# A change to a kernel

A Trainium2 kernel in raw Bass. Each change is traced through the code before it is run; then its result is given, and at the end why.

## The inputs

From the reference program:

~~~python
kernel_name = 'mk_conv_attn_hybrid_d2_conv_nchw128_r4_3943ef'
~~~

The reference program's inputs, by name, type and shape:

~~~text
x: float32 [16, 32, 16, 16]
L0_conv_weight_comp: float32 [32, 169]
L0_conv_kpe: float32 [1, 1, 51, 51]
L1_attn_Wq: float32 [32, 32]
L1_attn_bq: float32 [32]
L1_attn_Wk: float32 [32, 32]
L1_attn_bk: float32 [32]
L1_attn_Wv: float32 [32, 32]
L1_attn_bv: float32 [32]
L1_attn_Wo: float32 [32, 32]
L1_attn_bo: float32 [32]
L1_attn_Ws: float32 [32, 1]
L1_attn_bs: float32 [1]
L1_ffn_ffn_w1: float32 [33, 19, 32, 128]
L1_ffn_ffn_b1: float32 [33, 19, 128]
L1_ffn_ffn_w2: float32 [33, 19, 128, 32]
L1_ffn_ffn_b2: float32 [33, 19, 32]
L1_ffn_wq: float32 [33, 19, 32, 32]
L1_ffn_wk: float32 [33, 19, 32, 32]
L1_ffn_wv: float32 [33, 19, 32, 32]
L1_ffn_wo: float32 [33, 19, 32, 32]
L1_ffn_attn_mask: bool [33, 19]
L1_ffn_ffn_mask: bool [33, 19]
~~~

## The kernel

This version passes the check below. Parts that the changes do not touch are left out, as marked.

~~~python
import numpy as np
import concourse.bass as bass
from concourse import mybir
from contextlib import ExitStack
F32 = mybir.dt.float32
BF16 = mybir.dt.bfloat16
I32 = mybir.dt.int32
U32 = mybir.dt.uint32
U8 = mybir.dt.uint8
U16 = mybir.dt.uint16
ALU = mybir.AluOpType
ACT = mybir.ActivationFunctionType
AX = mybir.AxisListType
P = 128
B, C, HW = 16, 32, 16
S = HW * HW
NH = S // P
NG = B * C // P
GB = B // NG
KS = 51
R = KS // 2
YH = P // HW
# ... lines 23 to 29 left out
NOPS, NSTEPS, HID = 19, 33, 128
# ... lines 31 to 56 left out
    same = (rows[:, None] // 32 == rows[None, :] // 32) & (rows[:, None] % B == rows[None, :] % B)
# ... lines 58 to 76 left out
def build(nc, d):
    with ExitStack() as ctx:
        def sb(name, shape, dt=F32):
            return ctx.enter_context(nc.sbuf_tensor(name, shape, dt))
        def sem(name):
            return ctx.enter_context(nc.semaphore(name))
        constf = sb("constf", [P, NG * C + NG * B + P + NSTEPS + NOPS])
        ident = sb("ident", [P, P])[:, :]
        at = [0]
# ... lines 86 to 100 left out
        eps = sb("eps", [P, 1])
# ... lines 102 to 122 left out
        table = sb("table", [1, 1])
# ... lines 124 to 126 left out
        kt = sb("kt", [P, NG, S])
# ... lines 128 to 135 left out
        hT = sb("hT", [P, NG, S])
        outT = sb("outT", [P, NG, S])
        qT = sb("qT", [P, NG, S])
        v = sb("v", [P, NH, B, C])
        relu = big[:, 0:GB * NG * S].rearrange("p (q g s) -> p q g s", q=GB, g=NG)
        probT = [big[:, (GB * NG + NH * i) * S:(GB * NG + NH * (i + 1)) * S].rearrange("p (h s) -> p h s", h=NH)
                 for i in range(B)]
        NSH = 8
        sh = [sb(f"shifted{i}", [P, NH, S]) for i in range(NSH)]
        nmax = sb("nmax", [P, B, NH])
        sinv = sb("sinv", [P, NG, S])
        yn = sb("yn", [P, NG, S])
# ... lines 148 to 152 left out
        wvl, wor, bvc = wl2[:, 0:GB * C], wl2[:, GB * C:GB * C + C], wl2[:, GB * C + C:GB * C + C + 1]
        bqs = sb("bqs", [P, 1])
        bdq = sb("bdq", [P, NG * C])
        bdk = sb("bdk", [P, NG * C])
        bdv = sb("bdv", [P, NG * C])
# ... lines 158 to 164 stand in the diff
        diff = sb("diff", [B, S])
        dsum = sb("dsum", [C, C])
# ... lines 167 to 171 left out
        masks8 = sb("masks8", [NOPS, 2, NSTEPS], U8)
        maskf = sb("maskf", [NOPS, 2, NSTEPS])
# ... lines 174 to 178 left out
        tab = sb("tab", [1, NOPS * (NSTEPS + 1)], I32)
        row = sb("row", [1, C])
# ... lines 181 to 191 left out
        psum = ctx.enter_context(nc.psum_tensor("bank", [P, 8 * 512], F32))
        bank = [psum[:, i * 512:(i + 1) * 512] for i in range(8)]
        s_xrev, s_xin, s_id, s_cf, s_mask, s_wx0, s_wx, s_kx, s_wl1, s_wl2, s_tabl = (sem(n) for n in (
            "reversed_x_loaded", "x_loaded", "identity_loaded", "constf_loaded", "mask_loaded", "first_filter_weights_loaded", "filter_weights_loaded", "kpe_loaded",
            "attn_weights_loaded", "attn_value_weights_loaded", "step_masks_loaded"))
        s_gather, s_chosen, s_spread = sem("gather_loaded"), sem("chosen_loaded"), sem("spread_loaded")
        s_tabi, s_tabmove = sem("step_table_ready"), sem("step_table_moved")
        s_wA, s_wF, s_out = sem("step_attn_weights_loaded"), sem("step_ffn_weights_loaded"), sem("out_stored")
        s_dve = sem("dve_chain")
        s_zero = sem("pool_constants_written")
        s_filtD, s_filtP = sem("filter_rows_by_dve"), sem("filter_rows_by_pool")
        s_toep, s_toepA, s_toepD = sem("toeplitz_in_psum"), sem("toeplitz_copied_by_act"), sem("toeplitz_copied_by_dve")
        s_mean, s_xc, s_sq, s_vh, s_vhs, s_vp, s_std, s_rstd = (sem(n) for n in (
            "mean_in_psum", "x_centred", "x_squared", "half_vars_in_psum", "half_vars_copied", "vars_in_psum",
            "deviation_ready", "rstd_ready"))
# ... lines 207 to 214 stand in the diff
            "first_groups_normed", "last_groups_normed", "first_token0_in_psum"))
# ... lines 216 to 221 stand in the diff
        s_h0, s_h0r, s_rowc = sem("token0_hidden_in_psum"), sem("token0_hidden_ready"), sem("token0_copied")
        s_fin = sem("out_ready")
        s_seen2 = sem("loads_seen_by_pool")
        block = ctx.enter_context(nc.Block())
        def wait(eng, s, base, k):
            if type(base) is int and base + k <= 0:
                return
            eng.wait_ge(s, base + k)
        RING = 2
        NPAIR = B // 2
        YBANKS = (6, 7)
        NT = NE // 4
        TBANK = [(0, 1, 5, 7, 6)[n % 5] for n in range(3 * NT)] + [(0, 1, 5, 7)[n % 4] for n in range(NT)]
        STATS = 4
# ... lines 236 to 256 stand in the diff
        K_CNT = K_V + NG
        K_RES = K_CNT + 1
        K_ATT = K_RES + NH
        STATIC = CONVT + PRE + RESY
        assert K_ATT + NG == len(STATIC)
        LATT = LPRE + ATTY
# ... lines 263 to 272 stand in the diff
            return sum(o == who for o in owners)
        class Tasks:
            def __init__(self, owners, at=0, a=0, d=0, y0=len(LPRE)):
                self.owners, self.at, self.a, self.d, self.y0 = owners, at, a, d, y0
            def bank(self, k):
                return bank[YBANKS[(k - self.y0) % 2] if k >= self.y0 else 8 - RING + k % RING]
            def fill_wait(self, pe, k):
                if k >= RING:
                    who = self.owners[k - RING]
                    n = count(who, self.owners[:k - RING + 1])
                    wait(pe, s_da if who == "A" else s_dd, self.a if who == "A" else self.d, n)
                elif k == 0:
                    wait(pe, s_da, self.a, 0)
                    wait(pe, s_dd, self.d, 0)
            def filled(self, eng, k):
                wait(eng, s_task, self.at, k + 1)
            def drained(self, eng, k):
                wait(eng, s_da, self.a, count("A", self.owners[:k]))
                wait(eng, s_dd, self.d, count("D", self.owners[:k]))
        st = Tasks(STATIC, y0=K_ATT)
        def rep(ap, n):
            p, m = ap.shape
            return ap.unsqueeze(1).broadcast_to([p, n, m])
# ... lines 296 to 376 left out
        def attention_pool(pool, masked, between, reg_att=None):
            for b in range(B):
                if masked:
                    pool.wait_ge(s_nm, b + 1)
                else:
                    att = pool.snap(reg_att) + 1
                    pool.wait_ge(s_nm, att)
                    pool.reg_alu(reg_att, reg_att, 1, ALU.add)
                for ih in range(NH):
                    last = nc.gpsimd.tensor_scalar(sh[b % NSH][:, ih, :], sh[b % NSH][:, ih, :], -1.0 if masked else 1.0,
                                                   nmax[:, b, ih:ih + 1], ALU.mult, ALU.add)
                last.then_inc(s_sh, 1)
                between(b)
        @block.gpsimd
        def _(pool):
            nc.gpsimd.memset(ones256[:, :], 1.0 / S).then_inc(s_zero, 1)
            nc.gpsimd.memset(eps[:, :], 1e-5).then_inc(s_zero, 1)
# ... lines 394 to 399 left out
                filter_rows(ck, pool, nc.gpsimd.tensor_tensor, s_filtP)
            pool.wait_ge(s_id, 16)
# ... lines 402 to 420 stand in the diff
                pool.alloc_register("pool_" + n) for n in ("code", "op", "step", "kind", "round"))
            pool.reg_mov(reg_r, 1)
            pool.wait_ge(s_tabmove, 32)
            pool.wait_ge(s_op, 1)
            pool.reg_load(reg_op, opi[0:1, 0:1])
            op = pool.snap(reg_op, min_val=0, max_val=NOPS - 1)
            pool.reg_load(reg_code, tab[0:1, bass.ds(op * (NSTEPS + 1) + NSTEPS, 1)])
# ... lines 428 to 452 left out
        def product_pe(pe, t, k, lhsT, rhs, cols):
            t.fill_wait(pe, k)
            pe.matmul(t.bank(k)[:, 0:cols], lhsT, rhs, start=True, stop=True).then_inc(s_task, 1)
        def transposed_pe(pe, k, src, h):
            st.fill_wait(pe, k)
            for g in range(NG):
                mm = pe.transpose(st.bank(k)[:, g * P:(g + 1) * P], flat(src[:, h, g * GB:(g + 1) * GB, :]), ident)
# ... lines 460 to 463 left out
        def score_pe(pe, b, h, keys):
            g, rows, at_row = strip(b)
            mm = pe.matmul(bank[b % 4][:, h * S:(h + 1) * S], qT[rows, g, h * P:(h + 1) * P], keys[rows, g, :],
                           start=True, stop=True, tile_position=at_row)
            if h == NH - 1:
                mm.then_inc(s_S, 1)
        def scores_pe(pe, bs, keys):
            for h in range(NH):
                for b in bs:
                    score_pe(pe, b, h, keys)
        def turn_pe(pe, base, b):
            wait(pe, s_sh, base, b + 1)
            if b >= 2:
                wait(pe, s_P, base, b - 1)
            for jh in range(NH):
                for ih in range(NH):
                    mm = pe.transpose(bank[4 + b % 2][:, jh * S + ih * P:jh * S + (ih + 1) * P],
                                      sh[b % NSH][:, ih, jh * P:(jh + 1) * P], ident)
# ... lines 482 to 521 stand in the diff
                for h in range(NH + 1):
                    if h:
                        pe.wait_ge(s_lnc, NH * n + h)
                    spare(SPAREB, SPARE)
            def spare(into, n):
                for i in range(n):
                    pe.matmul(into, ident[:, 0:P // 2].bitcast(BF16), constf[:, 0:2 * P].bitcast(BF16), start=True, stop=True)
# ... lines 529 to 531 left out
            def toeplitz(ck):
                for i in range(NT):
# ... lines 534 to 539 left out
                    if TBANK[n] in TBANK[:n]:
                        last = max(m for m in range(n) if TBANK[m] == TBANK[n])
                        pe.wait_ge(s_toepA if TOEP[last] == "A" else s_toepD, count(TOEP[last], TOEP[:last + 1]))
                    for u in range(4):
                        a0 = 4 * i + 3 - u
                        mm = pe.transpose(bank[TBANK[n]][:, u * P:(u + 1) * P], flat(filt[:, ck, a0:a0 + YH, :]), ident)
                    mm.then_inc(s_toep, 1)
            def convolve(j):
# ... lines 548 to 552 left out
                for cg in (2 * j, 2 * j + 1):
                    for hi in range(NH):
                        for q in range(GB):
# ... lines 556 to 560 left out
                            mm = pe.matmul(bank[CBANK[cg]][q * 32:q * 32 + rows, (cg % 2) * S:(cg % 2 + 1) * S], left,
                                           flat(toep[:, c, (1 - hi) * YH:(3 - hi) * YH, :]), start=(hi == 0), stop=(hi == 1),
                                           tile_position=(0, q * 32))
                mm.then_inc(s_conv, 1)
            def to_tokens(j):
                for who, s in (("A", s_convA), ("D", s_convD)):
                    wait(pe, s, 0, count(who, CDRAIN[:2 * j + 2]))
                for h in range(NH):
                    for cg in (2 * j, 2 * j + 1):
                        mm = pe.transpose(psum[:, TOKENS[h] * 512 + cg * P:TOKENS[h] * 512 + (cg + 1) * P],
# ... lines 571 to 576 left out
            for h in range(NH):
                mm = pe.matmul(bank[STATS], ones256[:, :], flat(xrev[:, h, :, :]), start=(h == 0), stop=(h == NH - 1))
# ... lines 579 to 583 left out
            for cg in range(CG):
                mm = pe.matmul(bank[STATS][:, cg:cg + 1], flat(sqc[:, cg * GB:(cg + 1) * GB, :, :]), ones256[:, 0:1],
                               start=True, stop=True)
            mm.then_inc(s_vh, 1)
# ... lines 588 to 597 left out
            to_tokens(2)
            to_tokens(3)
# ... lines 600 to 610 stand in the diff
                transposed_pe(pe, K_PRE + h, xh, h)
            spare(bank[0], 3)
            pe.wait_ge(s_bd, 1)
            st.drained(pe, K_CUR)
            st.fill_wait(pe, K_CUR)
            for g in range(NG):
                mm = pe.matmul(st.bank(K_CUR)[0:B, 0:S], wsb[:, g, :], xt[:, g, :], start=(g == 0), stop=(g == NG - 1))
            mm.then_inc(s_task, 1)
# ... lines 619 to 622 left out
            pe.wait_ge(s_bdv, 1)
# ... lines 624 to 639 left out
            def before_spikes():
                scores_pe(pe, (0, 1, 2, 3), kt)
                spare(bank[5], 22)
                pe.wait_ge(s_spk, 1)
                st.fill_wait(pe, K_CNT)
                pe.matmul(st.bank(K_CNT)[:, 0:S], onesb[:, :], spk[:, :], start=True, stop=True).then_inc(s_task, 1)
                for h in range(NH):
                    transposed_pe(pe, K_RES + h, tok, h)
                spare(bank[5], 6)
# ... lines 649 to 666 stand in the diff
                                   start=(k == 0), stop=(k == NV - 1))
                mm.then_inc(s_rv, 1)
            def scale(g):
                if g == NG - 1:
                    pe.wait_ge(s_ri2, 1)
# ... lines 672 to 692 stand in the diff
            scale(2)
            spare(bank[1], 3)
            scale(3)
            def weight_products(into=PBANK):
                pe.reg_alu(reg_next, reg_code, 2, ALU.bitwise_and)
                with pe.If(pe.snap(reg_next) != 0):
# ... lines 699 to 701 left out
                    for i in range(2):
                        pe.matmul(bank[into[i]][:, 0:P], wa[:, i * GB * C:(i + 1) * GB * C],
                                  rep(wa[:, (2 * GB + i) * C:(2 * GB + i + 1) * C], NG), start=True, stop=True).then_inc(s_wp, 1)
            weight_products(FIRSTP)
            with pe.While(lambda: pe.snap(reg_code) < NONE):
# ... lines 707 to 725 left out
                def outputs(t, k, ns):
                    for i, n in enumerate(ns):
                        for q in range(GB):
                            mm = pe.matmul(bank[ZBANK[n]][q * C:(q + 1) * C, 0:S], w2s, relu[:, q, n, :],
                                           start=True, stop=True, tile_position=(0, q * C))
                        mm.then_inc(s_task, 1)
                def token0(kind):
                    pe.matmul(TOKEN0[kind][:, 0:1], w1r[0:C, :], hT[0:C, 0, 0:1], start=True, stop=True,
                              tile_position=(0, 0)).then_inc(s_h0, 1)
                def token0_row(kind):
                    ffns = pe.snap(reg_ffns)
                    pe.wait_ge(s_h0r, ffns)
                    pe.matmul(TOKEN0[kind][0:1, C:2 * C], h0[:, 0:1], w2s, start=True, stop=False)
                    pe.matmul(TOKEN0[kind][0:1, C:2 * C], b2s, ident[:, 0:C], start=False, stop=True).then_inc(s_row, 1)
                    pe.reg_alu(reg_ffns, reg_ffns, 1, ALU.add)
                with pe.If(kind == 1):
                    t = Tasks(FF, pe.snap(reg_task), pe.snap(reg_da), pe.snap(reg_dd))
                    pe.wait_ge(s_hlo, 2)
# ... lines 744 to 758 stand in the diff
                pe.reg_alu(reg_step, reg_code, 2, ALU.logical_shift_right)
# ... lines 760 to 762 left out
                with pe.If(kind >= 2):
                    att = pe.snap(reg_att)
                    t = Tasks(LATT, pe.snap(reg_task), pe.snap(reg_da), pe.snap(reg_dd))
                    wp = pe.snap(reg_wp)
# ... lines 767 to 799 stand in the diff
                    k = K_HF + 2 * GB
# ... lines 801 to 817 stand in the diff
                    pe.wait_ge(s_dd, dd)
                    pe.matmul(TOKEN0[2][0:1, C:2 * C], hT[:, 0, 0:1], ident[:, 0:C], start=True, stop=True).then_inc(s_row, 1)
                    next_step(pe, b, reg_r, reg_op, reg_code)
                    weight_products()
        def attention_act(act, base, masked, meanwhile=(), between=None):
            if masked:
                for h in range(NH):
                    st.filled(act, K_RES + h)
                    nc.scalar.activation(outT[:, :, h * P:(h + 1) * P], st.bank(K_RES + h)[:, :].rearrange("p (g s) -> p g s", g=NG),
                                         ACT.Identity, bias=bor).then_inc(s_da, 1)
            def copy_scores(b):
                wait(act, s_S, base, b + 1)
                if b >= NSH:
                    wait(act, s_T, base, b - NSH + 1)
                nc.scalar.activation(flat(sh[b % NSH]), bank[b % 4][:, :], ACT.Copy).then_inc(s_cp, 1)
            if not masked:
                for b in range(4):
# ... lines 835 to 849 stand in the diff
            act.dma_start(flat(kx[:, :, :]), d["kx"]).then_inc(s_kx, 16)
            def ln_act():
# ... lines 852 to 854 left out
                for h in range(NH):
                    hb = slice(h * B, (h + 1) * B)
                    act.wait_ge(s_lnv, h + 1)
                    nc.scalar.activation(dev[:, hb], var[:, hb], ACT.Sqrt, bias=eps[:, :], scale=1.0 / C).then_inc(s_lnd, 1)
            def copy_toep(ck):
                for n in range(ck * NT, (ck + 1) * NT):
                    if TOEP[n] == "A":
                        act.wait_ge(s_toep, n + 1)
                        dst, src = toep_block(n)
# ... lines 864 to 882 left out
            nc.scalar.activation(stdv[:, :], bank[STATS][:, CG:2 * CG], ACT.Sqrt, bias=eps[:, :]).then_inc(s_std, 1)
# ... lines 884 to 888 left out
            def copy(t, k, dst, src):
# ... lines 890 to 897 stand in the diff
            act.wait_ge(s_wl1, 16)
            st.filled(act, K_CUR)
            nc.scalar.activation(cur[:, :], st.bank(K_CUR)[0:B, 0:S], ACT.Identity, bias=bsr[0:B, :]).then_inc(s_da, 1)
            act.wait_ge(s_bd, 1)
            for g in range(NG):
                k = K_Q + g
                st.filled(act, k)
                nc.scalar.activation(qT[:, g, :], st.bank(k)[:, 0:S], ACT.Identity, bias=bqs[:, :], scale=SCALE).then_inc(s_da, 1)
            for g in range(NG):
                k = K_Q + NG + g
                st.filled(act, k)
                nc.scalar.activation(kt[:, g, :], st.bank(k)[:, 0:S], ACT.Identity, bias=bkr).then_inc(s_da, 1)
            def copy_values(t, k, g):
                t.filled(act, k)
                nc.scalar.activation(v[:, :, g * GB:(g + 1) * GB, :].rearrange("p h b c -> p h (b c)"),
                                     t.bank(k)[:, 0:S].rearrange("p (h n) -> p h n", h=NH), ACT.Copy).then_inc(s_da, 1)
# ... lines 914 to 917 left out
            def squared(g):
                act.wait_ge(s_rc, g + 1)
                done = nc.scalar.activation(sqT[:, g, :], bank[CENTREB[g]][:, 0:S], ACT.Square)
                if g >= 2:
                    cp = nc.scalar.activation(hT[:, g, :], bank[CENTREB[g]][:, 0:S], ACT.Copy)
                    if CENTREB[g] == VARB[g]:
                        done = cp
                done.then_inc(s_rq, 1)
            def deviation(g):
                act.wait_ge(s_rv, g + 1)
                nc.scalar.activation(devg[:, g, :], bank[VARB[g]][0:C, 0:C], ACT.Sqrt, bias=eps[0:C, :],
                                     scale=1.0 / C).then_inc(s_rd, 1)
            reg_att, reg_task = act.alloc_register("act_att"), act.alloc_register("act_task")
            act.reg_mov(reg_att, B)
            act.reg_mov(reg_task, len(STATIC))
            reg_ffns = act.alloc_register("act_ffns")
            act.reg_mov(reg_ffns, 1)
            reg_code, reg_op, reg_step, reg_kind, reg_r = (
# ... lines 936 to 953 stand in the diff
                act.reg_alu(reg_kind, reg_code, 3, ALU.bitwise_and)
                b = act.snap(reg_step, min_val=0, max_val=NSTEPS - 1)
                kind = act.snap(reg_kind)
                r = act.snap(reg_r)
                def token0(r, kind):
                    act.wait_ge(s_w1z, r)
                    ffns = act.snap(reg_ffns)
                    act.wait_ge(s_h0, ffns)
                    nc.scalar.activation(h0[:, :], TOKEN0[kind][:, 0:1], ACT.Relu, bias=b1s).then_inc(s_h0r, 1)
                    act.reg_alu(reg_ffns, reg_ffns, 1, ALU.add)
# ... lines 964 to 985 left out
                with act.If(kind >= 2):
                    att = act.snap(reg_att)
                    t = Tasks(LATT, act.snap(reg_task))
                    def queries(g):
                        t.filled(act, g)
# ... lines 991 to 997 stand in the diff
                with act.If(kind == 3):
                    b = act.snap(reg_step, min_val=0, max_val=NSTEPS - 1)
# ... lines 1000 to 1011 left out
        def _(dve):
            chain = {"base": 0, "n": 0}
            def link(ins):
                chain["n"] += 1
                ins.then_inc(s_dve, 1)
                dve.wait_ge(s_dve, chain["base"] + chain["n"])
            def copy_toep(ck):
                for n in range(ck * NT, (ck + 1) * NT):
                    if TOEP[n] == "D":
                        dve.wait_ge(s_toep, n + 1)
                        dst, src = toep_block(n)
# ... lines 1023 to 1067 left out
            def argmax_op(values):
                link(nc.vector.tensor_reduce(top[:, :], values, AX.X, ALU.max))
                link(nc.vector.scalar_tensor_tensor(hit[:, :], values, top[:, :], rank, ALU.is_ge, ALU.mult))
                link(nc.vector.tensor_reduce(top[:, :], hit[:, :], AX.X, ALU.max))
                nc.vector.tensor_scalar(opi[:, :], top[:, :], -1.0, float(NOPS), ALU.mult, ALU.add).then_inc(s_op, 1)
# ... lines 1073 to 1138 left out
            wait(dve, s_dd, 0, count("D", STATIC[:K_CNT + 1]))
            nc.vector.tensor_tensor(negm[:, :, :], maskc[:, :, :], rep(spm[:, :], NH), ALU.add).then_inc(s_negm, 1)
            dve.wait_ge(s_negm, 1)
            def row_max(base, b, masked):
                if masked:
                    scores = bank[b % 4]
                    wait(dve, s_S, base, b + 1)
                    if b >= NSH:
                        wait(dve, s_T, base, b - NSH + 1)
                    for ih in range(NH):
                        m = nc.vector.tensor_tensor_reduce(sh[b % NSH][:, ih, :], scores[:, ih * S:(ih + 1) * S],
                                                           negm[:, ih, :], -1.0, -FLOOR, ALU.add, ALU.min, nmax[:, b, ih:ih + 1])
                else:
# ... lines 1152 to 1173 stand in the diff
                dve.wait_ge(s_rd, g + 1)
                nc.vector.reciprocal(invg[:, g, :], devg[:, g, :]).then_inc(s_ri1, 1)
                if g == NG - 1:
                    dve.wait_ge(s_ri1, g + 1)
                    placed(nc.vector, g).then_inc(s_ri2, 1)
            def normed(g):
# ... lines 1180 to 1190 stand in the diff
            dve.wait_ge(s_tabmove, 32)
            dve.wait_ge(s_op, 1)
            dve.reg_load(reg_op, opi[0:1, 0:1])
            masked_output(3)
            for g in range(2):
                dve.wait_ge(s_rq, g + 1)
                nc.vector.tensor_copy(hT[:, g, :], bank[CENTREB[g]][:, 0:S])
# ... lines 1198 to 1209 left out
            dve.reg_mov(reg_att, B)
            reg_wp, reg_ffa, reg_ffd = (dve.alloc_register("dve_" + n) for n in ("weight_products", "ffn_act", "ffn_dve"))
            dve.reg_mov(reg_wp, 0)
            dve.reg_mov(reg_ffa, count("A", STATIC))
            dve.reg_mov(reg_ffd, count("D", STATIC))
            dve.reg_mov(reg_task, len(STATIC))
            dve.reg_mov(reg_da, count("A", STATIC))
# ... lines 1217 to 1222 stand in the diff
                    r = dve.snap(reg_r)
                    ffa, ffd = dve.snap(reg_ffa), dve.snap(reg_ffd)
                    dve.wait_ge(s_da, ffa)
                    dve.wait_ge(s_dd, ffd)
# ... lines 1227 to 1245 left out
            with dve.While(lambda: dve.snap(reg_code) < NONE):
# ... lines 1247 to 1294 left out
                with dve.If(kind >= 2):
                    att = dve.snap(reg_att)
# ... lines 1297 to 1316 stand in the diff
                    finish(t, K_HF + 2 * GB + 2)
                    count_tasks(LATTF, True)
                    dve.reg_alu(reg_ffa, reg_da, 0, ALU.add)
                    dve.reg_alu(reg_ffd, reg_dd, 0, ALU.add)
                    place_next()
                with dve.If(kind == 2):
# ... lines 1323 to 1330 stand in the diff
                    with dve.If(dve.snap(reg_code) >= NONE):
                        dd = dve.snap(reg_dd)
                        dve.wait_ge(s_dd, dd)
# ... lines 1334 to 1354 left out
    columns = _np.array([[group_of(HW - 1 - k) for k in line] for line in shifts])
    kper = g["L0_conv_kpe"][0, 0, :, ::-1]
    at = {n: g["L1_attn_" + n] for n in ("Wq", "Wk", "Wv", "Wo", "Ws", "bq", "bk", "bv", "bo", "bs")}
# ... lines 1358 to 1382 left out
~~~

## The check

Each version is built for the chip and then run in the instruction-level simulator with its race detector on. The run must end, and the outputs must be finite and agree with the reference within bounds. A version can fail by a data race, a semaphore race, a deadlock, NaN or inf, wrong values, a read of memory that it has not written, or a refusal by the build. The simulator fills memory that was never written with NaN and refuses most reads of bytes that still belong to an earlier tile.

## Change 1, to the kernel above

~~~diff
--- before.py
+++ after.py
@@ -158,7 +158,6 @@
         bda = sb("bda", [P, NG * C])
         wsb = sb("wsb", [P, NG, B])
         wvo = sb("wvo", [P, P])
-        bvo = sb("bvo", [P, C])
         cur = sb("cur", [B, S])
         mem = sb("mem", [B, S])
         dec = [sb(f"dec{i}", [B, S + 1]) for i in range(2)]
@@ -207,8 +206,8 @@
         s_conv, s_convA, s_convD = sem("conv_in_psum"), sem("conv_scaled_by_act"), sem("conv_scaled_by_dve")
         s_lnc, s_lns, s_lnv, s_lnd, s_ln = (sem(n) for n in (
             "half_centred", "half_squared", "variance_ready", "ln_deviation_ready", "half_normed"))
-        s_bd, s_bdv, s_spk, s_negm, s_vb = (sem(n) for n in (
-            "block_weights_ready", "value_weights_ready", "spikes_ready", "mask_ready", "v_bias_added"))
+        s_bd, s_bdv, s_spk, s_negm = (sem(n) for n in (
+            "block_weights_ready", "value_weights_ready", "spikes_ready", "mask_ready"))
         s_cen, s_rc, s_rq, s_rv, s_rd, s_ri1, s_ri2, s_ri3, s_rb, s_hlo, s_hhi, s_row0 = (sem(n) for n in (
             "centring_matrix_ready", "group_centred_in_psum", "group_squared", "group_variance_in_psum", "group_deviation_ready",
             "group_deviation_inverted", "last_group_scale_placed", "group_scale_placed", "group_scale_in_psum",
@@ -216,6 +215,7 @@
         s_task, s_da, s_dd = sem("task_in_psum"), sem("task_drained_by_act"), sem("task_drained_by_dve")
         s_S, s_nm, s_cp, s_sh, s_T, s_P = (sem(n) for n in (
             "scores_in_psum", "row_max_ready", "scores_copied", "scores_shifted", "shiftedT_in_psum", "exponentials_ready"))
+        s_sums = sem("last_groups_sums_in_psum")
         s_resP, s_resD = sem("residual_added_by_pool"), sem("residual_added_by_dve")
         s_w1z, s_row, s_op, s_seen, s_wp, s_bd2 = sem("ffn_weights_placed"), sem("token0_in_psum"), sem("op_ready"), sem("op_seen_by_pool"), sem(
             "step_weight_products_in_psum"), sem("step_block_weights_ready")
@@ -236,21 +236,21 @@
         CBANK = (2, 2, 3, 3, 2, 3, 0, 1)
         CDRAIN = "AADDADAD"
         TOKENS = (4, 6)
-        WVO = (bank[2], bank[3])
+        WVO = bank[2]
         SPAREB = bank[0]
         WARM = 20
         TOEP = "AADADA" + "ADAADA" + "ADADAD" + "ADADAD"
         CONVT = "DD"
-        PRE = "A" + "A" + "AD" + "A" + "AAAA" + "AAAA" + "AAAA" + "D" + "AA"
+        PRE = "A" + "AD" + "A" + "AAAA" + "AAAA" + "AAAA" + "D" + "AA"
         ATTY = "DDDD"
         RESY = "DDDD"
         CENTREB = (1, 2, 3, 6)
         VARB = (0, 4, 5, 7)
-        LPRE = "AAAA" + "ADAD"
+        LPRE = "AADD" + "ADAD"
         FF = "ADAD" + "ADAD" + "AAAD"
         K_CONVT = 0
         K_WVO = K_CONVT + len(CONVT)
-        K_PRE = K_WVO + 2
+        K_PRE = K_WVO + 1
         K_CUR = K_PRE + NH
         K_Q = K_CUR + 1
         K_V = K_Q + 2 * NG
@@ -263,10 +263,11 @@
         SPARE = 7
         LATTF = LATT + "AAAA" + "ADAD" + "AAAD"
         K_HF = len(LATT)
-        HBANK = ((0, 1, 2, 3), (6, 5, 7, 4))
-        TOKEN0 = {1: bank[4], 2: bank[4], 3: bank[3]}
-        FIRST0 = bank[0]
-        ZBANK = (0, 1, 0, 1)
+        HBANK = ((4, 1, 2, 3), (6, 5, 7, 0))
+        SUMBANK = {NG - 2: 0, NG - 1: 5}
+        TOKEN0 = {1: bank[0], 2: bank[4], 3: bank[3]}
+        FIRST0 = bank[6]
+        ZBANK = (4, 1, 5, 0)
         PBANK = (2, 3)
         FIRSTP = (1, 2)
         def count(who, owners):
@@ -402,19 +403,16 @@
             wait(pool, s_da, 0, count("A", STATIC[:K_PRE]))
             pool.wait_ge(s_cf, 16)
             nc.gpsimd.tensor_tensor(bdv[:, :], wvo[:, :], blk, ALU.mult).then_inc(s_bdv, 1)
-            for g in range(NG):
-                wait(pool, s_da, 0, count("A", STATIC[:K_V + g + 1]))
-                for h in range(NH):
-                    vg = v[:, h, g * GB:(g + 1) * GB, :]
-                    nc.gpsimd.tensor_tensor(vg, vg, rep(bvo[:, :], GB), ALU.add).then_inc(s_vb, 1)
             def residual(g):
                 wait(pool, s_dd, 0, count("D", STATIC[:K_ATT + g + 1]))
                 wait(pool, s_da, 0, count("A", STATIC[:K_ATT]))
                 nc.gpsimd.tensor_tensor(outT[:, g, :], outT[:, g, :], yn[:, g, :], ALU.add).then_inc(s_resP, 1)
             def residuals(b):
-                if b >= 12 and (b - 12) % 3 == 0:
-                    residual((b - 12) // 3)
+                if b == 2 * GB + 3:
+                    residual(0)
             attention_pool(pool, True, residuals)
+            residual(1)
+            residual(2)
             reg_att = pool.alloc_register("pool_att")
             pool.reg_mov(reg_att, B)
             reg_code, reg_op, reg_step, reg_kind, reg_r = (
@@ -482,40 +480,80 @@
             mm.then_inc(s_T, 1)
         def weigh_pe(pe, base, t, k0, g):
             t.drained(pe, k0 + max(g - 1, 0))
-            if t is st and g == 0:
-                pe.wait_ge(s_vb, NG * NH)
             wait(pe, s_P, base, GB * (g + 1))
-            out = bank[YBANKS[g % 2]]
             for jh in range(NH):
                 for q in range(GB):
                     b = g * GB + q
-                    pe.matmul(out[q * C:(q + 1) * C, 0:S], v[:, jh, b, :], probT[b][:, jh, :],
-                              start=(jh == 0), stop=(jh == NH - 1), tile_position=(0, q * C))
+                    mm = pe.matmul(bank[YBANKS[g % 2]][q * C:(q + 1) * C, 0:S], v[:, jh, b, :], probT[b][:, jh, :],
+                                   start=(jh == 0), stop=(jh == NH - 1), tile_position=(0, q * C))
+            if g in SUMBANK:
+                mm.then_inc(s_task, 1)
+        def sums_pe(pe, base, t, g):
+            wait(pe, s_P, base, GB * (g + 1))
+            out = bank[SUMBANK.get(g, YBANKS[g % 2])]
             if t is st:
                 pe.matmul(out[:, S:2 * S], onesq[:, :], tiny[:, :], start=True, stop=False)
             for jh in range(NH):
                 for q in range(GB):
                     mm = pe.matmul(out[q * C:(q + 1) * C, S:2 * S], onesc[:, :], probT[g * GB + q][:, jh, :],
                                    start=t is not st and jh == 0, stop=(jh == NH - 1), tile_position=(0, q * C))
-            mm.then_inc(s_task, 1)
-        def attention_pe(pe, base, t, k0, keys, ahead, masked, between):
+            if g in SUMBANK:
+                mm.then_inc(s_sums, B // 2)
+            else:
+                mm.then_inc(s_task, 1)
+        def next_scores_pe(pe, base, keys, masked, g):
+            wait(pe, s_nm if masked else s_cp, base, GB * g - (0 if masked else B))
+            scores_pe(pe, range(GB * g, GB * (g + 1)), keys)
+        def masked_attention_pe(pe, t, k0, keys, ahead, token0):
             ahead()
-            for g in range(NG):
-                if g or masked:
-                    turn_pe(pe, base, GB * g)
-                if g and not (masked and g == 1):
-                    turn_pe(pe, base, GB * g + 1)
+            turn_pe(pe, 0, 0)
+            next_scores_pe(pe, 0, keys, True, 1)
+            for b in (1, 2, 3, 4):
+                turn_pe(pe, 0, b)
+            next_scores_pe(pe, 0, keys, True, 2)
+            turn_pe(pe, 0, 5)
+            turn_pe(pe, 0, 6)
+            weigh_pe(pe, 0, t, k0, 0)
+            sums_pe(pe, 0, t, 0)
+            turn_pe(pe, 0, 7)
+            turn_pe(pe, 0, 8)
+            next_scores_pe(pe, 0, keys, True, 3)
+            turn_pe(pe, 0, 9)
+            turn_pe(pe, 0, 10)
+            weigh_pe(pe, 0, t, k0, 1)
+            turn_pe(pe, 0, 11)
+            turn_pe(pe, 0, 12)
+            token0()
+            sums_pe(pe, 0, t, 1)
+            turn_pe(pe, 0, 13)
+            turn_pe(pe, 0, 14)
+            sums_pe(pe, 0, t, 2)
+            turn_pe(pe, 0, 15)
+            pe.wait_ge(s_op, 1)
+            weigh_pe(pe, 0, t, k0, 2)
+            sums_pe(pe, 0, t, 3)
+            weigh_pe(pe, 0, t, k0, 3)
+        def step_attention_pe(pe, base, t, k0, keys, token0):
+            turn_pe(pe, base, 2)
+            turn_pe(pe, base, 3)
+            for g in range(1, NG):
+                turn_pe(pe, base, GB * g)
+                turn_pe(pe, base, GB * g + 1)
                 if g + 1 < NG:
-                    wait(pe, s_nm if masked else s_cp, base, GB * (g + 1) - (0 if masked else B))
-                    scores_pe(pe, range(GB * (g + 1), GB * (g + 2)), keys)
-                    if masked and g < 2:
-                        turn_pe(pe, base, GB * g + 1)
-                    if g:
-                        weigh_pe(pe, base, t, k0, g - 1)
-                else:
-                    between()
-                turn_pe(pe, base, GB * g + 2)
-                turn_pe(pe, base, GB * g + 3)
+                    next_scores_pe(pe, base, keys, False, g + 1)
+                    turn_pe(pe, base, GB * g + 2)
+                    turn_pe(pe, base, GB * g + 3)
+                    weigh_pe(pe, base, t, k0, g - 1)
+                    if g == NG - 2:
+                        token0()
+                    sums_pe(pe, base, t, g - 1)
+        def step_attention_end_pe(pe, base, t, k0):
+            sums_pe(pe, base, t, NG - 2)
+            turn_pe(pe, base, B - 2)
+            turn_pe(pe, base, B - 1)
+            weigh_pe(pe, base, t, k0, NG - 2)
+            sums_pe(pe, base, t, NG - 1)
+            weigh_pe(pe, base, t, k0, NG - 1)
         @block.tensor
         def _(pe):
             def keep_clock(n):
@@ -600,11 +638,13 @@
             def values(t, k, src, g, w):
                 t.fill_wait(pe, k)
                 for h in range(NH):
-                    mm = pe.matmul(t.bank(k)[:, h * P:(h + 1) * P], src[:, g, h * P:(h + 1) * P], w, start=True, stop=True)
+                    out = t.bank(k)[:, h * P:(h + 1) * P]
+                    mm = pe.matmul(out, src[:, g, h * P:(h + 1) * P], w, start=True, stop=t is not st)
+                    if t is st:
+                        mm = pe.matmul(out, bvc.broadcast_to([C, P]), rep(wor, GB), start=False, stop=True)
                 mm.then_inc(s_task, 1)
             pe.wait_ge(s_wl2, 16)
-            pe.matmul(WVO[0][:, 0:P], wvl, rep(wor, NG), start=True, stop=True).then_inc(s_task, 1)
-            pe.matmul(WVO[1][:, 0:C], bvc.broadcast_to([C, P]), wor, start=True, stop=True).then_inc(s_task, 1)
+            pe.matmul(WVO[:, 0:P], wvl, rep(wor, NG), start=True, stop=True).then_inc(s_task, 1)
             keep_clock(0)
             for h in range(NH):
                 pe.wait_ge(s_ln, h + 1)
@@ -649,18 +689,18 @@
             def first_token0():
                 pe.wait_ge(s_resP, 1)
                 pe.wait_ge(s_cen, 1)
-                pe.wait_ge(s_nm, B)
                 pe.matmul(FIRST0[0:1, C:2 * C], outT[:, 0, 0:1], centre[:, 0:C], start=True, stop=True).then_inc(s_row0, 1)
-            attention_pe(pe, 0, st, K_ATT, kt, before_spikes, True, lambda: None)
-            first_token0()
-            weigh_pe(pe, 0, st, K_ATT, NG - 2)
+            masked_attention_pe(pe, st, K_ATT, kt, before_spikes, first_token0)
             def centred(g):
-                if g < 2:
+                if g < NG - 1:
                     pe.wait_ge(s_resP, g + 1)
                 else:
-                    pe.wait_ge(s_resD, g - 1)
+                    pe.wait_ge(s_resD, 1)
                 pe.matmul(bank[CENTREB[g]][:, 0:S], centre[:, :], outT[:, g, :], start=True, stop=True).then_inc(s_rc, 1)
             def variance(g):
+                for last, b in SUMBANK.items():
+                    if b == VARB[g]:
+                        wait(pe, s_dd, 0, count("D", STATIC[:K_ATT + last + 1]))
                 pe.wait_ge(s_rq, g + 1)
                 for k in range(NV):
                     mm = pe.matmul(bank[VARB[g]][0:C, 0:C], gather[:, k, :], sqT[:, g, k * C:(k + 1) * C],
@@ -672,21 +712,18 @@
                 else:
                     pe.wait_ge(s_ri3, g + 1)
                 pe.matmul(bank[VARB[g]][:, S:2 * S], spread[:, :], invs[:, g, :], start=True, stop=True).then_inc(s_rb, 1)
-            centred(0)
-            centred(1)
-            weigh_pe(pe, 0, st, K_ATT, NG - 1)
-            pe.wait_ge(s_op, 1)
             pe.reg_load(reg_op, opi[0:1, 0:1])
             pe.wait_ge(s_gather, 16)
             pe.wait_ge(s_spread, 16)
-            variance(0)
-            variance(1)
+            centred(0)
+            centred(1)
             op = pe.snap(reg_op, min_val=0, max_val=NOPS - 1)
             pe.reg_load(reg_code, tab[0:1, bass.ds(op * (NSTEPS + 1) + NSTEPS, 1)])
             centred(2)
+            variance(0)
+            variance(1)
+            centred(3)
             variance(2)
-            spare(bank[6], 3)
-            centred(3)
             scale(0)
             variance(3)
             scale(1)
@@ -744,15 +781,16 @@
                     wait(pe, s_da, t.a, -1)
                     pe.wait_ge(s_w1z, r)
                     token0(1)
+                    spare(bank[6], 2)
+                    token0_row(1)
                     hidden(r, 0, False)
-                    token0_row(1)
                     pe.wait_ge(s_hhi, 2)
                     t.drained(pe, 0)
                     hidden(r, 1, False)
                     next_step(pe, b, reg_r, reg_op, reg_code)
                     t.drained(pe, GB)
                     outputs(t, 2 * GB, (0, 1))
-                    t.drained(pe, 2 * GB + 2)
+                    t.drained(pe, 2 * GB)
                     outputs(t, 2 * GB + 2, (2, 3))
                     weight_products()
                     count_tasks(FF, False)
@@ -767,33 +805,34 @@
                     wait(pe, s_bd2, wp, 2)
                     pe.wait_ge(s_hlo, 2)
                     pe.wait_ge(s_hhi, 2)
-                    def ahead():
-                        product_pe(pe, t, 0, bda[:, :], hT[:, 0, :], S)
-                        product_pe(pe, t, 1, bda[:, :], hT[:, 1, :], S)
-                        t.drained(pe, 1)
-                        scores_pe(pe, (0, 1, 2, 3), hT)
-                        product_pe(pe, t, 2, bda[:, :], hT[:, 2, :], S)
-                        product_pe(pe, t, 3, bda[:, :], hT[:, 3, :], S)
-                        for g in range(NG - 1):
-                            values(t, NG + g, hT, g, bdv[:, :])
-                        turn_pe(pe, att, 0)
-                        turn_pe(pe, att, 1)
-                        values(t, 2 * NG - 1, hT, NG - 1, bdv[:, :])
+                    wait(pe, s_da, t.a, -1)
+                    for g in range(2):
+                        pe.matmul(t.bank(g)[:, 0:S], bda[:, :], hT[:, g, :], start=True, stop=True).then_inc(s_task, 1)
+                    t.drained(pe, 1)
+                    scores_pe(pe, (0, 1, 2, 3), hT)
+                    product_pe(pe, t, 2, bda[:, :], hT[:, 2, :], S)
+                    product_pe(pe, t, 3, bda[:, :], hT[:, 3, :], S)
+                    values(t, NG, hT, 0, bdv[:, :])
+                    values(t, NG + 1, hT, 1, bdv[:, :])
+                    next_scores_pe(pe, att, hT, False, 1)
+                    values(t, NG + 2, hT, 2, bdv[:, :])
+                    turn_pe(pe, att, 0)
+                    turn_pe(pe, att, 1)
+                    values(t, NG + 3, hT, 3, bdv[:, :])
                     def first_hidden():
                         pe.wait_ge(s_w1z, r)
+                        pe.wait_ge(s_cp, att)
                         t.drained(pe, len(LPRE) + 1)
                         token0(3)
-                    attention_pe(pe, att, t, len(LPRE), hT, ahead, False, first_hidden)
+                    step_attention_pe(pe, att, t, len(LPRE), hT, first_hidden)
                 with pe.If(kind == 3):
                     b = pe.snap(reg_step, min_val=0, max_val=NSTEPS - 1)
                     t = Tasks(LATTF, pe.snap(reg_task), pe.snap(reg_da), pe.snap(reg_dd))
                     att = pe.snap(reg_att)
                     token0_row(3)
-                    weigh_pe(pe, att, t, len(LPRE), NG - 2)
-                    weigh_pe(pe, att, t, len(LPRE), NG - 1)
+                    step_attention_end_pe(pe, att, t, len(LPRE))
                     t.drained(pe, len(LPRE) + 2)
                     hidden(r, 0, True)
-                    spare(bank[5], 4)
                     next_step(pe, b, reg_r, reg_op, reg_code)
                     t.drained(pe, K_HF)
                     hidden(r, 1, True)
@@ -801,17 +840,15 @@
                     t.drained(pe, K_HF + GB)
                     outputs(t, k, (0, 1))
                     weight_products()
-                    t.drained(pe, k + 2)
+                    t.drained(pe, k)
                     outputs(t, k + 2, (2, 3))
-                    spare(bank[6], 4)
                     count_tasks(LATTF, True)
                 with pe.If(kind == 2):
                     b = pe.snap(reg_step, min_val=0, max_val=NSTEPS - 1)
                     att = pe.snap(reg_att)
                     t = Tasks(LATT, pe.snap(reg_task), pe.snap(reg_da), pe.snap(reg_dd))
                     pe.reg_alu(reg_ffns, reg_ffns, 1, ALU.add)
-                    weigh_pe(pe, att, t, len(LPRE), NG - 2)
-                    weigh_pe(pe, att, t, len(LPRE), NG - 1)
+                    step_attention_end_pe(pe, att, t, len(LPRE))
                     count_tasks(LATT, True)
                     da, dd = pe.snap(reg_da), pe.snap(reg_dd)
                     pe.wait_ge(s_da, da)
@@ -835,15 +872,16 @@
                     copy_scores(b)
                     if b < len(meanwhile):
                         meanwhile[b]()
-                for m in meanwhile[4:]:
-                    m()
+                copy_scores(4)
+                copy_scores(5)
+                meanwhile[4]()
             for b in range(B):
                 wait(act, s_T, base, b + 1)
                 nc.scalar.activation(flat(probT[b]), bank[4 + b % 2][:, :], ACT.Exp).then_inc(s_P, 1)
                 if not masked and b % GB == 1 and b + GB < B:
-                    for q in range(GB):
+                    for q in range(2 if b == 1 else 0, GB):
                         copy_scores(b + 3 + q)
-                if not masked and b == B - 3:
+                if not masked and b == B - GB - 1:
                     between()
         @block.scalar
         def _(act):
@@ -890,8 +928,7 @@
                 t.filled(act, k)
                 nc.scalar.activation(dst, src, ACT.Copy).then_inc(s_da, 1)
             ln_act()
-            copy(st, K_WVO, wvo[:, :], WVO[0][:, 0:P])
-            copy(st, K_WVO + 1, bvo[:, :], WVO[1][:, 0:C])
+            copy(st, K_WVO, wvo[:, :], WVO[:, 0:P])
             def copy_half(k, h, dst):
                 copy(st, k, dst[:, :, h * P:(h + 1) * P], st.bank(k)[:, :].rearrange("p (g s) -> p g s", g=NG))
             copy_half(K_PRE, 0, xt)
@@ -936,18 +973,19 @@
                 act.alloc_register("act_" + n) for n in ("code", "op", "step", "kind", "round"))
             act.reg_mov(reg_r, 1)
             act.wait_ge(s_tabmove, 32)
-            squared(0)
+            nc.scalar.activation(table[:, :], eps[0:1, :], ACT.Sqrt)
             act.wait_ge(s_op, 1)
             act.reg_load(reg_op, opi[0:1, 0:1])
             op = act.snap(reg_op, min_val=0, max_val=NOPS - 1)
+            act.reg_load(reg_code, tab[0:1, bass.ds(op * (NSTEPS + 1) + NSTEPS, 1)])
+            squared(0)
             squared(1)
-            nc.scalar.activation(table[:, :], eps[0:1, :], ACT.Sqrt)
             squared(2)
-            for g in range(NG - 1):
-                deviation(g)
-            act.reg_load(reg_code, tab[0:1, bass.ds(op * (NSTEPS + 1) + NSTEPS, 1)])
-            squared(NG - 1)
-            deviation(NG - 1)
+            deviation(0)
+            deviation(1)
+            squared(3)
+            deviation(2)
+            deviation(3)
             nc.scalar.activation(table[:, :], eps[0:1, :], ACT.Exp)
             with act.While(lambda: act.snap(reg_code) < NONE):
                 act.reg_alu(reg_step, reg_code, 2, ALU.logical_shift_right)
@@ -991,7 +1029,7 @@
                         nc.scalar.activation(qT[:, g, :], t.bank(g)[:, 0:S], ACT.Copy).then_inc(s_da, 1)
                     queries(0)
                     queries(1)
-                    attention_act(act, att, False, (lambda: queries(2), lambda: queries(3),
+                    attention_act(act, att, False, (lambda: None, lambda: None, lambda: None,
                                                     lambda: copy_values(t, NG, 0), lambda: copy_values(t, NG + 2, 2)),
                                   lambda: token0(r, 3))
                     act.reg_alu(reg_att, reg_att, B, ALU.add)
@@ -1152,22 +1190,26 @@
                     wait(dve, s_cp, base, b + 1 - B)
                     m = nc.vector.tensor_reduce(nmax[:, b, :], sh[b % NSH][:, :, :], AX.X, ALU.max, negate=True)
                 m.then_inc(s_nm, 1)
-            def normed_output(t, k, g, to):
-                t.filled(dve, k)
-                link(nc.vector.reciprocal(sinv[:, g, :], bank[YBANKS[g % 2]][:, S:2 * S]))
+            def normed_output(t, k, g, to, base):
+                if g in SUMBANK:
+                    wait(dve, s_sums, base, (g - 1) * B // 2)
+                else:
+                    t.filled(dve, k)
+                link(nc.vector.reciprocal(sinv[:, g, :], bank[SUMBANK.get(g, YBANKS[g % 2])][:, S:2 * S]))
+                if g in SUMBANK:
+                    t.filled(dve, k)
                 return nc.vector.tensor_tensor(to[:, g, :], bank[YBANKS[g % 2]][:, 0:S], sinv[:, g, :], ALU.mult)
             def masked_output(g):
-                normed_output(st, K_ATT + g, g, yn).then_inc(s_dd, 1)
-                if g >= 2:
+                normed_output(st, K_ATT + g, g, yn, 0).then_inc(s_dd, 1)
+                if g == NG - 1:
                     wait(dve, s_dd, 0, count("D", STATIC[:K_ATT + g + 1]))
                     wait(dve, s_da, 0, count("A", STATIC[:K_ATT]))
                     nc.vector.tensor_tensor(outT[:, g, :], outT[:, g, :], yn[:, g, :], ALU.add).then_inc(s_resD, 1)
-            def attention_dve(base, masked, output, early=()):
+            def attention_dve(base, masked, output, after):
                 for b in range(B):
                     row_max(base, b, masked)
-                    if b == 3:
-                        for e in early:
-                            e()
+                    if b in after:
+                        after[b]()
                     if b % GB == 3 and b >= 2 * GB:
                         output(b // GB - 2)
             def inverted(g):
@@ -1180,11 +1222,12 @@
                 dve.wait_ge(s_rb, g + 1)
                 nc.vector.tensor_tensor(hT[:, g, :], bank[VARB[g]][:, S:2 * S], hT[:, g, :],
                                         ALU.mult).then_inc(s_hlo if g < 2 else s_hhi, 1)
-            attention_dve(0, True, masked_output)
+            def pick_first():
+                dve.wait_ge(s_row0, 1)
+                link(nc.vector.tensor_copy(row[:, :], FIRST0[0:1, C:2 * C]))
+                argmax_op(row[:, 0:NOPS])
+            attention_dve(0, True, masked_output, {B - 1: pick_first})
             dve.wait_ge(s_chosen, 16)
-            dve.wait_ge(s_row0, 1)
-            link(nc.vector.tensor_copy(row[:, :], FIRST0[0:1, C:2 * C]))
-            argmax_op(row[:, 0:NOPS])
             masked_output(2)
             reg_code, reg_op, reg_step, reg_kind, reg_r = (
                 dve.alloc_register("dve_" + n) for n in ("code", "op", "step", "kind", "round"))
@@ -1217,6 +1260,8 @@
             dve.reg_mov(reg_dd, count("D", STATIC))
             dve.reg_mov(reg_r, 1)
             reg_next = dve.alloc_register("dve_next_kind")
+            reg_end = dve.alloc_register("dve_attention_ends")
+            dve.reg_mov(reg_end, B)
             def place_next():
                 dve.reg_alu(reg_next, reg_code, 3, ALU.bitwise_and)
                 with dve.If(dve.snap(reg_next) == 1):
@@ -1297,20 +1342,27 @@
                     chain["base"], chain["n"] = dve.snap(reg_c), 0
                     t = Tasks(LATT, dve.snap(reg_task))
                     def output(g):
-                        normed_output(t, len(LPRE) + g, g, hT).then_inc(s_dd, 1)
+                        normed_output(t, len(LPRE) + g, g, hT, att).then_inc(s_dd, 1)
                     def copy_values(g):
                         t.filled(dve, NG + g)
                         nc.vector.tensor_copy(v[:, :, g * GB:(g + 1) * GB, :].rearrange("p h b c -> p h (b c)"),
                                               t.bank(NG + g)[:, 0:S].rearrange("p (h n) -> p h n", h=NH)).then_inc(s_dd, 1)
-                    attention_dve(att, False, output, (lambda: copy_values(1), lambda: copy_values(3)))
+                    def queries(g):
+                        t.filled(dve, g)
+                        nc.vector.tensor_copy(qT[:, g, :], t.bank(g)[:, 0:S]).then_inc(s_dd, 1)
+                    queries(2)
+                    queries(3)
+                    attention_dve(att, False, output, {3: lambda: copy_values(1), 5: lambda: copy_values(3)})
                     dve.reg_alu(reg_c, reg_c, chain["n"], ALU.add)
                 with dve.If(kind == 3):
                     b = dve.snap(reg_step, min_val=0, max_val=NSTEPS - 1)
                     chain["base"], chain["n"] = dve.snap(reg_c), 0
                     t = Tasks(LATTF, dve.snap(reg_task), dve.snap(reg_da), dve.snap(reg_dd))
                     pick_op(r, 3)
-                    normed_output(t, len(LPRE) + NG - 2, NG - 2, hT).then_inc(s_dd, 1)
-                    normed_output(t, len(LPRE) + NG - 1, NG - 1, hT).then_inc(s_dd, 1)
+                    att = dve.snap(reg_end)
+                    normed_output(t, len(LPRE) + NG - 2, NG - 2, hT, att).then_inc(s_dd, 1)
+                    normed_output(t, len(LPRE) + NG - 1, NG - 1, hT, att).then_inc(s_dd, 1)
+                    dve.reg_alu(reg_end, reg_end, B, ALU.add)
                     next_step(dve, b, reg_r, reg_op, reg_code)
                     hidden(t, K_HF + GB, 1)
                     weight_diagonals()
@@ -1323,8 +1375,10 @@
                     b = dve.snap(reg_step, min_val=0, max_val=NSTEPS - 1)
                     chain["base"], chain["n"] = dve.snap(reg_c), 0
                     t = Tasks(LATT, dve.snap(reg_task))
-                    normed_output(t, len(LPRE) + NG - 2, NG - 2, hT).then_inc(s_dd, 1)
-                    normed_output(t, len(LPRE) + NG - 1, NG - 1, hT).then_inc(s_dd, 1)
+                    att = dve.snap(reg_end)
+                    normed_output(t, len(LPRE) + NG - 2, NG - 2, hT, att).then_inc(s_dd, 1)
+                    normed_output(t, len(LPRE) + NG - 1, NG - 1, hT, att).then_inc(s_dd, 1)
+                    dve.reg_alu(reg_end, reg_end, B, ALU.add)
                     pick_op(r, 2)
                     count_tasks(LATT, True)
                     next_step(dve, b, reg_r, reg_op, reg_code)
~~~

### Trace

1. Hunks in order.
 - `bvo` is dropped and semaphore `s_vb` with it. `s_sums` is new.
 - `WVO` is now one bank. `PRE` loses one A. `LPRE` becomes AADDADAD. `K_PRE` is `K_WVO + 1`.
 - `HBANK`, `TOKEN0`, `FIRST0` and `ZBANK` get new banks, and `SUMBANK = {2: 0, 3: 5}` appears.
 - Pool loses the bias add, and residuals 0 to 2 move to it.
 - `weigh_pe` is split into `weigh_pe` and `sums_pe`. Masked and step attention are rewritten.
 - `values` adds the bias by matmul. The `centred`/`variance` order changes and variance gains a wait.
 - Kind 1 moves `token0_row` forward. Output drains are shortened. Kinds 2 and 3 get a new prologue.
 - ACT reorders copies, squares and deviations. DVE takes queries 2 and 3, picks the first op after row 15, and gains `reg_end`.

2. Task numbers. CONVT is 0-1, WVO 2, K_PRE 3, K_CUR 5, K_Q 6, K_V 14, K_CNT 18, K_RES 19, K_ATT 21. PRE has 1+2+1+12+1+2 = 19 entries, so STATIC has 2+19+4 = 25 = K_ATT+4, and the assert holds. Bank parity shifts. Task 3 goes to bank 7 after `owners[1]` = D, hence s_dd>=2. Task 4 goes to bank 6, whose own wait is on WVO (A), but the earlier s_dd>=2 already covers task 1. Pool's count of A below K_PRE is 1, exactly the `wvo` copy.

3. Is the value bias still right without `bvo`? For `st`, `out` gets `start=True, stop=False`, then `bvc.broadcast_to([C, P])` times `rep(wor, GB)` with `start=False`. That is [32,128] against [32,4,32], 128 columns, every token row receiving bv·Wo, as the old add did. The h=1 start clears the bank's bits only after h=0 has finished accumulating, and data stays. `v` is complete at the ACT copy, counted in s_da, and `weigh_pe` calls `t.drained(pe, k0 ...)`. The s_vb waiter and its increments both go.

4. Masked attention, can it stall? PE: turn 0, scores group 1 (s_nm>=4), turns 1-4, group 2 (s_nm>=8), turns 5-6, weigh 0, sums 0, turns 7-8, group 3 (s_nm>=12). Row 8 needs s_T>=1 and row 11 s_T>=4, both issued. DVE after row 11 runs output(0), needing task K_ATT, which sums 0 raises. Rows 12-15 need group 3 and s_T>=8, all issued. Then `pick_first` waits for s_row0. PE reaches `token0()` after turn 12, needing s_resP>=1. Pool does residual(0) at b==11, needing output(0) and ACT's copies into `outT`. Turns 13-15 need s_nm 14-16, given before `pick_first`. No cycle.

5. Banks there. `FIRST0` is bank 6. Group 0 was read out of it before s_resP, and weigh 2 refills it only after `pe.wait_ge(s_op, 1)`, which follows the row copy. Sums 2 starts bank 0 after turn 14, so s_nm>=15 and row 12 has left that bank. Sums 3 starts bank 5 after s_P>=16, so the last exponential read is over. Groups 0 and 1 share a bank with their sums. The whole-bank bit clear by `onesq` comes after both weigh passes, so no open accumulation is hit.

6. Semaphore `s_sums`. Masked: 8, then 16. DVE waits `(g-1)*B//2`: g=2 gives 8, g=3 gives 16. First step: PE brings 24 and 32, and DVE with `reg_end`=16 waits 24 and 32. Kinds 2 and 3 each add 16 once. `s_task` is raised by sums for g=0,1 and by weigh for g=2,3, in the order 0,1,2,3.

7. Normalisation start. `centred(0)` and `centred(1)` write banks 1 and 2 after s_op, hence after row 15. `variance(0)` writes bank 0, where DVE may still read sums 2. The loop gives s_dd through K_ATT+2, which closes it. `variance(2)` in bank 5 waits through K_ATT+3. `centred(3)` in bank 6 waits `s_resD` 1, after DVE's last output. `centred(2)` waits s_resP>=3, raised by Pool's residual(2). ACT order squared 0,1,2, deviation 0,1, squared 3 matches PE's centred 0-2, variance 0-1, centred 3. DVE copies banks 1 and 2 only after s_rq, apart from ACT's square.

8. Step prologue. Tasks 0 and 1 go raw into banks 6 and 7 with s_da>=a-1 as the only wait on the task counters s_da and s_dd. Do those banks hold unread data? After an FF the last tasks are A,A,A,D in banks 4,1,5,0. Banks 6 and 7 held hidden values drained before outputs 2 and 3. After kind 2 both counters were waited in full. After the masked part `s_hhi>=2` covers banks 6 and 7. hT 0 and 1 are done if z0 and z1 are the first two A outputs, which a-1 includes. `t.drained(pe, 1)` then demands a+1 and d, so z2, z3 and bank 0 are finished before scores 0-3 and products 2-3.

9. Step order. Values 4 and 5 wait d+1 and d+2, which is also what scores of groups 2 and 3 need from `qT`. Value 6 waits a+3 (ACT after copy 3). Value 7 waits d+3 (DVE at b=3), and DVE takes it at b=5, where turns 0 and 1 need only rows 0 and 1. Scores 1 wait s_cp>=4, scores 2 wait 8 (copies 6,7 after exp 1), scores 3 wait 12 (copies 8-11 after exp 5). Copies 12-15 follow exp 9. `first_hidden` waits all 16 copies, so bank 3 is free. ACT reads it after exp 11, and PE's token0 precedes turn 12. Sums 2 in bank 0 comes after that same full-copy wait. Each wait is met by earlier work.

10. Kind 3 FFN. Hidden half 0 takes banks 4,1,2,3, away from sums in 0 and 5. Half 1 uses 6,5,7,0 after `t.drained(pe, K_HF)`. Outputs 0,1 reuse 4 and 1 after half 0 drains, and 2,3 reuse 5 and 0 after `t.drained(pe, k)`, which covers all hidden tasks. Dropping the +2 is sound since the four ZBANK entries are distinct.

11. Kind 1 after an FF: `token0(1)` writes bank 0, where z3 (D) sat, with only a-1 on s_da. The further gate is `pe.wait_ge(s_w1z, r)`. DVE's `place_next` for kind 1 first waits `s_da, ffa` and `s_dd, ffd`. In kind 3 those registers are set from full counts just before it, so z3 is drained. The kind 1 DVE body is left out, as is its ACT order, on which the earlier `token0_row(1)` wait for s_h0r depends. The token bank stays last in its HBANK half (bank 0 replacing 4), so the unseen `hidden` keeps its pairing. `spare(bank[6], 2)` hits a drained bank.

12. Weighing. No printed line shows a failure. The riskiest access is token0 into bank 0 over z3, closed by `dve.wait_ge(s_dd, ffd)` ahead of the placed weights. Next is variance(0) over sums 2, closed by its new s_dd wait. What remains is the hidden kind 1 code. Forecast: the version should pass.

Verdict before the run: it passes the check (chance of passing: 80 in 100).

### Result

The version passed the check.

## Why change 1 passed

A near version failed with a data race:

~~~text
PsumBankConflict: PSUM bank conflict (core 0): PE WRITE(bank) and the earlier PE WRITE(bank) both use PSUM bank 3, partitions 0-31, and nothing orders them: the earlier instruction is PE instruction #644 and engine PE is only synchronized with PE instructions through #636. PSUM collision: two Tensor Engine matmuls from different row tiles (stationary operands at SBUF partitions 96 and 0, tiling mode 32x128) write the same PSUM bank quadrant (partitions 0-127 and 0-127) without ordering. The PE array runs different row tiles of one tiling mode concurrently; on trn2 this is NRT error 1004 (PSUM_COLLISION) at 4 or more fp32 columns per matmul and silently wrong sums at 1-2 columns.
[cut]
~~~

From that version to this one:

~~~diff
--- before.py
+++ after.py
@@ -544,7 +544,7 @@
                     turn_pe(pe, base, GB * g + 2)
                     turn_pe(pe, base, GB * g + 3)
+                    weigh_pe(pe, base, t, k0, g - 1)
                     if g == NG - 2:
                         token0()
-                    weigh_pe(pe, base, t, k0, g - 1)
                     sums_pe(pe, base, t, g - 1)
         def step_attention_end_pe(pe, base, t, k0):
@@ -822,4 +822,5 @@
                     def first_hidden():
                         pe.wait_ge(s_w1z, r)
+                        pe.wait_ge(s_cp, att)
                         t.drained(pe, len(LPRE) + 1)
                         token0(3)
@@ -833,5 +834,4 @@
                     t.drained(pe, len(LPRE) + 2)
                     hidden(r, 0, True)
-                    spare(bank[7], 1)
                     next_step(pe, b, reg_r, reg_op, reg_code)
                     t.drained(pe, K_HF)
~~~

The easiest place to break is `token0(3)` in the step attention. It writes `TOKEN0[3]`, bank 3, from the row tile at partition 0 (`w1r[0:C, :]`, `tile_position=(0, 0)`). Score 15 also goes to bank 3 (`bank[b % 4]`), likely from the row tile at partition 96, since `strip` is not printed. The change moves `token0` from after turns 12 and 13 to the `g == NG - 2` trip, after group 3's scores and turns 10 and 11.

In the old place `turn_pe` protected it. Turn 12 waits `s_P` at base+11, and on ACT's FIFO queue exp 10 follows `copy_scores` 12 to 15. In the new place the last turn is 11, whose wait is base+10. That is met by exp 9, before those copies.

`pe.wait_ge(s_cp, att)` restores the order. `att` starts at 16, and copy 15 itself waits for `s_S`, so score 15 is complete and bank 3 is read.

The near version lacks that line. Its message names PE writes in bank 3 from partitions 96 and 0. Moving `weigh_pe(…, 1)` puts its `t.drained` wait, which `first_hidden` already exceeds, and a wait for `s_P` at base+8, below turn 11's base+10, ahead of `token0`, so it likely does not order the pair. The rule comes from the message and from the Trainium skill's PSUM page: different row tiles of one tiling mode must not write one bank quadrant unordered.

On a chip. No chip run of this version is shown, and a pass in the simulator leaves that open.

The trace in hindsight. The forecast was right. Step 9 decided it: "`first_hidden` waits all 16 copies, so bank 3 is free" names the guarding line. It argues only that the scores have been read. It does not mention that scores and `token0` are different row tiles, the hazard the near version hit. Without the wait, ACT's read of bank 3 would also be unordered with the write (not run).

No recounted number is false. Step 1 misreads one hunk: it says that residuals 0 to 2 move to Pool, but Pool already added 0 and 1 (at b 12 and 15), and only residual 2 moves there from DVE. Step 12's ranking, "riskiest access is token0 into bank 0 over z3", misses the place that really broke; that is bank 3.

Step 11 rested on the left-out kind 1 bodies and `hidden`. The pass settles, for the simulator, its doubt about the earlier `token0_row(1)`, and the no-stall arguments of steps 4 and 9.

To carry over. When a small matmul on one row tile is moved earlier on PE, find the last matmul from another row tile into the same PSUM bank. Then recount which semaphore wait still proves that matmul complete and its result read.
